# A change to a kernel

A Trainium2 kernel in raw Bass. Each change is traced through the code before it is run; then its result is given, and at the end why.

## The inputs

From the reference program:

~~~python
kernel_name = 'mk_gps_d1_gnn_r8_b77f11'
~~~

The reference program's inputs, by name, type and shape:

~~~text
x: float32 [1250, 768]
src: int32 [41250]
dst: int32 [41250]
L0_gnn_W1: float32 [768, 2048]
L0_gnn_att_src1: float32 [4, 512]
L0_gnn_att_dst1: float32 [4, 512]
L0_gnn_b1: float32 [2048]
L0_gnn_W2: float32 [2048, 768]
L0_gnn_att_src2: float32 [1, 768]
L0_gnn_att_dst2: float32 [1, 768]
L0_gnn_b2: float32 [768]
L0_mix_qkv_w: float32 [2304, 768]
L0_mix_qkv_b: float32 [2304]
L0_mix_proj_w: float32 [768, 768]
L0_mix_proj_b: float32 [768]
L0_mix_rf: float32 [256, 96]
L0_ffn_Wg: float32 [768, 4]
L0_ffn_bg: float32 [4]
L0_ffn_Wge: float32 [4, 768, 8]
L0_ffn_bge: float32 [4, 8]
L0_ffn_W1: float32 [32, 768, 384]
L0_ffn_b1: float32 [32, 384]
L0_ffn_W2: float32 [32, 384, 768]
L0_ffn_b2: float32 [32, 768]
~~~

## The kernel

This version passes the check below. Parts that the changes do not touch are left out, as marked.

~~~python
from contextlib import ExitStack
import concourse.bass as bass
from concourse import mybir
F32 = mybir.dt.float32
F16 = mybir.dt.float16
BF16 = mybir.dt.bfloat16
I32 = mybir.dt.int32
ALU = mybir.AluOpType
ACT = mybir.ActivationFunctionType
AX = mybir.AxisListType
N = 1250
NT = 10
P = N // NT
D = 768
KD = D // 128
H1 = 4
C1 = 512
F1 = H1 * C1
KF = F1 // 128
# ... lines 20 to 29 left out
NW = 40
SPLIT = 4
SLO = 314
PADNODE = NW * WIN - 1
BIG = 1.0e30
# ... lines 35 to 37 left out
NE = 32
NG = 4
EPG = NE // NG
# ... lines 41 to 49 left out
SLOPE = 0.2
PM = 112
EPS = 1e-5
class Chain:
    def __init__(self, eng, sem):
        self.eng, self.sem, self.base, self.i, self.per, self.j = eng, sem, 0, 0, 0, 0
    def start(self, i, per):
        self.base += self.j
        self.i, self.per, self.j = i, per, 0
    def end(self, count):
        assert self.j == self.per, (self.j, self.per)
        self.base += count * self.per
        self.i, self.per, self.j = 0, 0, 0
    def __call__(self, ins):
# ... lines 64 to 69 stand in the diff
    def sem(self, name):
        self.sems.append(self.nc.alloc_semaphore(name=name))
        return self.sems[-1]
    def clear(self):
        self.nc.clear_and_free_semaphores(self.sems)
        self.sems = []
        with self.nc.Block(no_gpsimd_drain=True):
            pass
def rows_dma(eng, dst, src, sem):
    eng.dma_start(dst[0:PM], src[0:PM]).then_inc(sem, 16)
    eng.dma_start(dst[PM:P], src[PM:P]).then_inc(sem, 16)
def sb(nc, st, name, shape, dt=F32):
    return st.enter_context(nc.sbuf_tensor(name, shape, dt))
def pb(nc, st, name, shape, dt=F32):
    return st.enter_context(nc.psum_tensor(name, shape, dt))
# ... lines 85 to 90 left out
def norm_phase(nc, cx, x, ident, xnT, src, dst, keyT, sloT, spans, counting, rf_dram, rfT, rf_loaded, load_next):
# ... lines 92 to 98 left out
    blank, loaded, iotas, key_ready, turned, span_ready, span_max, copied = (
        cx.sem("edge_" + s) for s in
        ("blank", "loaded", "iotas", "key_ready", "turned", "span_ready", "span_max", "copied"))
    dve_step = cx.sem("norm_dve_step")
# ... lines 103 to 110 left out
    with ExitStack() as st:
# ... lines 112 to 153 left out
        def _(pool):
# ... lines 155 to 159 left out
            pool.memset(ident[:], 0.0).then_inc(id_done, 1)
# ... lines 161 to 168 left out
            pool.partition_all_reduce(allb[:], best[:], EGP, bass.bass_isa.ReduceOp.max).then_inc(span_max, 1)
        @block.vector
        def _(dve):
# ... lines 172 to 196 left out
            def scale(g):
# ... lines 198 to 221 left out
            for g in range(EG):
                step(dve.tensor_scalar(c1[:], win[:], float(WIN - 1), rng[:, 0, g:g + 1], ALU.add, ALU.is_ge))
                step(dve.scalar_tensor_tensor(c1[:], win[:], rng[:, 1, g:g + 1], c1[:], ALU.is_le, ALU.mult))
                for e in range(2):
                    ins = dve.scalar_tensor_tensor(best[:, e, :], c1[:], row1[:, e, g:g + 1], best[:, e, :],
# ... lines 227 to 254 left out
        def _(act):
# ... lines 256 to 263 left out
            def normalise(t):
                g = [lo <= t < hi_ for lo, hi_ in GROUPS].index(True)
                act.wait_ge(scale_ready, g + 1)
                if t >= RING:
                    act.wait_ge(transposed, t - RING + 1)
                act.activation(xn[t % RING][:], xa[:, t, :], ACT.Identity, scale=rstd[:, t:t + 1],
                               bias=shift[:, t:t + 1]).then_inc(xn_ready, 1)
# ... lines 271 to 301 left out
def numerator(nc, cx, tag, half, rfT, qT, kv, attn, load_next):
    HH, A, HT = MH // 2, MD + 1, NT // 2
    feat, exped, num, num_used = (cx.sem(tag + s) for s in ("feat", "exped", "num", "num_used"))
    dve_step = cx.sem(tag + "num_step")
# ... lines 306 to 363 left out
def proj_phase(nc, cx, attn, w, w_loaded, proj_b, gnn_b2, x, xr, x_loaded, x1_dram, ident, W2, a_src2, a_dst2, wa2):
    (loaded, turned, copied_a, copied_d, projected, summed, biased) = (
        cx.sem("proj_" + s) for s in ("loaded", "turned", "copied_a", "copied_d", "projected", "summed", "biased"))
    a2_loaded, wa2_step = cx.sem("proj_a2_loaded"), cx.sem("proj_wa2_step")
    stores = [cx.sem(f"proj_stores{b}") for b in range(XR)]
    KC = 4
    w2_loaded = [cx.sem(f"proj_w2_loaded{c}") for c in range(KF // KC)]
    with ExitStack() as st:
        w2s = sb(nc, st, "proj_w2s", [128, KF, D])
        a2 = sb(nc, st, "proj_a2", [128, 2, D])
        junk = sb(nc, st, "proj_junk", [128, 2, D])
        bias = sb(nc, st, "proj_bias", [128, 2, D])
# ... lines 376 to 473 left out
def load_mix_weights(sp, half, wqkvT, qkv_b, w, brow, w_loaded, b_loaded):
    HW = D // 2
# ... lines 476 to 479 left out
def mix_half_phase(nc, cx, half, rfT, rf_loaded, xnT, ident, w, brow, w_loaded, b_loaded, attn, gnn_w1, a_src, a_dst,
                   wa, keyT, sloT, spans, counting, ct_dram, load_next):
    HH = MH // 2
    HW = HH * MD
# ... lines 484 to 496 left out
    dve_step = cx.sem(tag + "dve_step")
    a_loaded, wa_step = cx.sem(tag + "a_loaded"), cx.sem(tag + "wa_step")
    KH = KD // 2
    slice_loaded = [cx.sem(tag + f"slice_loaded{k}") for k in range(KD // 2)]
    with ExitStack() as st:
        qT = sb(nc, st, tag + "qT", [A, HH, N])
        kv = sb(nc, st, tag + "kv", [128, HH, 2, A])
        with ExitStack() as st1:
            ws = [sb(nc, st1, tag + f"w1_slice{k}", [128, F1]) for k in range(KH)]
            ab = sb(nc, st1, tag + "a", [128, 2, F1])
            junk = sb(nc, st1, tag + "junk", [128, 2, C1])
# ... lines 508 to 547 left out
            def _(dve):
# ... lines 549 to 555 left out
                with dve.register(tag + "count_turn_dve") as turn:
                    dve.reg_mov(turn, 1)
                    def window(i):
                        win = half * PER * NT + i
                        second, end = span(dve, win)
                        def rows(r):
# ... lines 562 to 577 left out
                    def attention_column(n):
# ... lines 579 to 586 left out
                        dve.tensor_tensor_reduce(out=junk[:, n % 2, :], in0=ws[k][:, hd * C1:(hd + 1) * C1],
                                                 in1=ab[:, side, hd * C1:(hd + 1) * C1], scale=1.0, scalar=0.0,
                                                 op0=ALU.mult, op1=ALU.add,
                                                 accum_out=wa[:, half * KH + k, col:col + 1]).then_inc(wa_step, 1)
                    columns = 2 * H1 * KH
                    pair = ((q_done, q_turned, q_evac, qsq, q_ready), (k_done, k_turned, k_evac, ksq, k_ready))
                    for t in range(NT):
                        for c, (done, turned, evac, squared, ready) in enumerate(pair):
                            dve.wait_ge(done, t + 1)
                            if t >= 1:
                                dve.wait_ge(turned, t)
# ... lines 598 to 619 left out
            def _(act):
# ... lines 621 to 625 left out
                for t in range(NT):
# ... lines 627 to 641 left out
                    act.activation(phik[:, 0:2, :], PH[:], ACT.Exp).then_inc(exped, 1)
                    keep_counts(PER * t + 1)
                    act.wait_ge(phi, 2 * t + 2)
                    act.activation(phik[:, 2:4, :], PH[:], ACT.Exp).then_inc(exped, 1)
            @block.tensor
            def _(pe):
                pe.sem_inc(used, RING)
# ... lines 649 to 686 left out
                with pe.register(tag + "count_turn_pe") as count:
                    pe.reg_mov(count, 1)
                    def window(i, second, end):
                        def rows(fresh):
# ... lines 691 to 709 left out
                    for t in range(NT):
# ... lines 711 to 719 left out
                        window(PER * t + 1, *span(pe, half * PER * NT + PER * t + 1))
                        features(t, 1)
                        if more:
# ... lines 723 to 729 stand in the diff
    MASK0, MAX_PER, MAX_PAIR, MT_PAIR = 1, 3, 16, 17
    J = 2 * H1
    turn_pair = lambda t: MASK0 + 4 * t // MAX_PER
# ... lines 733 to 739 left out
    rows_loaded, looped, masked, maxed, turned, copied, m_ready, m_turned, m_copied, m_stored, consts = (
        cx.sem("mask_" + s) for s in ("rows_loaded", "looped", "masked", "maxed", "turned", "copied", "m_ready",
                                      "m_turned", "m_copied", "m_stored", "consts"))
    w_loaded = [cx.sem(f"first_w_loaded{b}") for b in range(2)]
    loads = [cx.sem(f"mask_loaded{b}") for b in range(2)]
    mask_stores = [cx.sem(f"mask_mstored{b}") for b in range(2)]
# ... lines 746 to 757 stand in the diff
        large = sb(nc, st, "mask_large", [P, 1])
        big = sb(nc, st, "mask_big", [P, NT, H1])
        m = sb(nc, st, "mask_m", [P, NT, H1])
# ... lines 761 to 764 left out
        tiles = lambda bank, j, rows: bank[rows, 0:width[j] * P].rearrange("p (t d) -> p t d", d=P)
        B = lambda hd, i, j: w[hd % 2][:, i * HK:(i + 1) * HK, j * HC:(j + 1) * HC]
        S3 = xnT[:, 0:HK, TOK:N]
        C = lambda n, i, j: h[n // HT][0:P, n % HT + i * HT, j * HC:(j + 1) * HC]
        block = st.enter_context(nc.Block(no_gpsimd_drain=True))
# ... lines 770 to 776 stand in the diff
                         loads[t % 2])
            load_w(0)
            load_counts(0)
# ... lines 780 to 782 left out
            sp.dma_start(alT_dram, alT).then_inc(al_stored, 16)
            sp.wait_ge(al_stored, 16)
            for hd in range(H1):
                sp.dma_start(rows[:, hd, :], alT_dram[hd, :].partition_broadcast(128)).then_inc(rows_loaded, 16)
            for t in range(2, NT):
                sp.wait_ge(turned, 3 * (t - 1))
                sp.wait_ge(masked, t - 1)
                load_counts(t)
                if t == 5:
                    sp.wait_ge(p3_done, HT)
# ... lines 793 to 801 stand in the diff
            for hd in range(H1 - 1):
                pool.memset(h[hd][:, :, C1:C1 + 1], 1.0)
# ... lines 804 to 812 stand in the diff
                pool.wait_ge(mask_stores[b], 16 * (NT // 2))
                pool.wait_ge(c_stores[b], 16 * (NT // 2))
        @block.vector
        def _(dve):
            step = Chain(dve, dve_step)
            def loop(t):
                b = t % 2
                dve.wait_ge(loads[b], 32 * (t // 2 + 1))
                diag = ct[b][:, t * P:(t + 1) * P]
                dve.tensor_tensor(diag, diag, ident[0:P, 0:P], ALU.add).then_inc(looped, 1)
            def weight_sum(hd, i):
                W = WT[hd % 2]
                if i == 0:
# ... lines 826 to 840 stand in the diff
                if hd == 0:
                    if 1 <= t < NT - 1:
                        loop(t + 1)
                    dve.wait_ge(masked, t + 1)
                if i == 0:
# ... lines 846 to 852 stand in the diff
                first = MAX_PER * (n - MASK0)
                for i in range(first + part, first + (1 if part == 0 else MAX_PER)):
                    if 0 <= i < H1 * NT:
                        largest(i)
            def tile_of(n, add, done, i, j, bank):
# ... lines 858 to 861 left out
                dve.tensor_tensor(C(n, i, j), bank[:, 0:HC], old, ALU.add).then_inc(add, 1)
            dve.tensor_tensor(S1[:], xnT[:, 0:HK, TOK:N], xnT[:, HK:KD, TOK:N], ALU.add).then_inc(s_ready, 1)
            dve.wait_ge(s_ready, 1)
            dve.tensor_tensor(S2[:], S1[:], xnT[:, 0:HK, 0:TOK], ALU.subtract).then_inc(s_ready, 1)
# ... lines 866 to 869 left out
            dve.wait_ge(rows_done, CH)
            dve.tensor_tensor(S3, xnT[:, 0:HK, 0:TOK], S3, ALU.subtract).then_inc(s_ready, 1)
            dve.wait_ge(s_ready, 2)
# ... lines 873 to 887 stand in the diff
                    dve.wait_ge(maxed, H1 * NT)
                    dve.wait_ge(al_kept, 1)
                    step(dve.tensor_tensor(big[:], big[:], al[:, :, H1:2 * H1], ALU.add))
                    dve.scalar_tensor_tensor(m[:], big[:], SLOPE, big[:], ALU.mult, ALU.max).then_inc(m_ready, 1)
                if n == MT_PAIR:
                    for j in range(3):
                        dve.wait_ge(m_turned, j + 1)
                        dve.tensor_copy(mT[:, 4 * j * P:(4 * j + width[j]) * P], T[j][0:H1, 0:width[j] * P]
                                        ).then_inc(m_copied, 1)
        @block.scalar
        def _(act):
            def keep(n, i, j, use):
                act.wait_ge(x_done, 3 * n + use)
                act.activation(C(n, i, j), X[n % 2][:, 0:HC], ACT.Copy).then_inc(x_kept, 1)
            def make_mask(t):
                b = t % 2
                act.wait_ge(looped, t + 1)
# ... lines 905 to 911 stand in the diff
                    act.wait_ge(c_stores[b], 16 * (t // 2))
                for j in range(3):
                    act.wait_ge(turned, 3 * t + j + 1)
                    last = act.activation(co[b][:, 4 * j:4 * j + width[j], :], tiles(T[j], j, slice(0, P)), ACT.Copy)
                last.then_inc(copied, 1)
# ... lines 917 to 923 left out
            for n in range(PAIRS):
                if n == HT * (H1 - 1):
                    act.wait_ge(maxed, H1 * NT)
# ... lines 927 to 929 left out
                        make_mask(t)
                keep(n, 0, 1, 2)
                keep(n, 1, 0, 3)
# ... lines 933 to 938 stand in the diff
                for k in range(HK):
                    last = pe.matmul(bank[:, 0:HC], stationary(k), moving[:, k, :], start=fresh and k == 0,
                                     stop=k == HK - 1, skip_group_check=True)
                last.then_inc(done, 1)
            def first(n):
# ... lines 944 to 985 left out
            def turn(t):
                pe.wait_ge(looped, t + 1)
                if t == 0:
                    pe.wait_ge(al_kept, 1)
                else:
                    pe.wait_ge(copied, t)
                for j in range(3):
# ... lines 993 to 995 left out
                    last.then_inc(turned, 1)
# ... lines 997 to 1007 left out
            for n in range(PAIRS):
# ... lines 1009 to 1017 left out
                if n + 1 < PAIRS:
                    first(n + 1)
                third(n)
                if n == MAX_PAIR:
                    pe.wait_ge(copied, NT)
                    pe.wait_ge(m_ready, 1)
                    for j in range(3):
                        for t in range(width[j]):
# ... lines 1026 to 1048 stand in the diff
        oT = [sb(nc, st, f"gat1_oT{b}", [128, 4, P]) for b in range(2)]
        Z = [[pb(nc, st, f"gat1_Z{b}{j}", [P, HC + j]) for j in range(2)] for b in range(2)]
        T = [pb(nc, st, f"gat1_T{b}", [128, 4, P]) for b in range(2)]
        block = st.enter_context(nc.Block(no_gpsimd_drain=True))
        def heads(body):
            for hd in range(H1):
                body(hd, hd % 2, hd == 0, hd == H1 - 1)
        @block.sync
        def _(sp):
            sp.dma_start(brow[:], b1.partition_broadcast(128)).then_inc(b_loaded, 16)
            def load_rows(hd, b):
                sp.dma_start(rows[b][:, 0, :], alT_dram[bass.ds(hd + H1, 1), :].partition_broadcast(128)
# ... lines 1061 to 1074 stand in the diff
                    if last and t in (6, 7):
                        sp.wait_ge(stored[t - 6], (H1 - 1) * HT16 + 16)
                        sp.dma_start(first_pair[:, t - 6, :], h1T_dram[t - 6, :, :]).then_inc(first_loaded, 16)
            heads(body)
        @block.gpsimd
        def _(pool):
            pool.memset(w2[:, :, D + 2:D + 4], 0.0).then_inc(ext_ready, 1)
# ... lines 1082 to 1120 stand in the diff
                step(dve.reciprocal(rden[b][:], rden[b][:]))
                dve.scalar_tensor_tensor(o[b][:, 0:HC], Z[b][0][:], rden[b][:],
                                         brow[0:P, bass.ds(hd * C1, HC)], ALU.mult, ALU.add)
                step(dve.scalar_tensor_tensor(o[b][:, HC:C1], Z[b][1][:, 0:HC], rden[b][:],
                                              brow[0:P, bass.ds(hd * C1 + HC, HC)], ALU.mult, ALU.add))
                if not (isinstance(g, int) and g == 0):
                    dve.wait_ge(elu_ready, g)
                dve.tensor_scalar(mn[b][:], o[b][:], 0.0, None, ALU.min).then_inc(mn_ready, 1)
            def elu(hd, t):
# ... lines 1130 to 1145 stand in the diff
                        weights(hd + 1, t + 2 - NT)
                    elu(hd, t)
            heads(body)
        @block.scalar
        def _(act):
# ... lines 1151 to 1159 stand in the diff
                        exp_scores(hd, t + 2)
                    elif not last:
                        exp_scores(hd + 1, t + 2 - NT)
                    b = t % 2
                    act.wait_ge(mn_ready, hd * NT + (t + 3))
                    act.activation(mn[b][:], mn[b][:], ACT.Exp).then_inc(exp_mn, 1)
                    act.wait_ge(turned, hd * NT + (t + 3))
                    if not (first and t < 2):
                        act.wait_ge(stored[b], hd * HT16 + 16 * (t // 2))
                    act.activation(oT[b][:], T[b][:], ACT.Copy).then_inc(t_evac, 1)
                    act.wait_ge(t_evac, hd * NT + (t + 3))
# ... lines 1171 to 1173 left out
            for b in range(2):
                act.wait_ge(stored[b], H1 * HT16)
        @block.tensor
        def _(pe):
            pe.sem_inc(agg, 2)
# ... lines 1179 to 1185 stand in the diff
                        last = pe.matmul(Z[b][j][:], wt[b][:, s, :],
                                         h[hd][0:P, s, j * HC:(j + 1) * HC + j],
                                         start=(s == 0), stop=(s == NT - 1))
                last.then_inc(agg, 1)
            def turn(hd, t):
                b, g = t % 2, hd * NT + t
                pe.wait_ge(elu_ready, g + 1)
                pe.wait_ge(t_evac, g + 1)
                for f in range(4):
                    last = pe.transpose(T[b][:, f, :], o[b][:, f * 128:(f + 1) * 128], ident[0:P, 0:P])
                last.then_inc(turned, 1)
# ... lines 1197 to 1205 left out
def load_second_weights(eng, c, W2, w, w_loaded):
    KC, HW = 4, D // 2
    for j in range(2):
        eng.dma_start(w[:, c * KC:(c + 1) * KC, j * (HW + 2):j * (HW + 2) + HW],
                      W2[c * KC * 128:(c + 1) * KC * 128, j * HW:(j + 1) * HW].rearrange("(k p) n -> p k n", p=128)
                      ).then_inc(w_loaded, 16)
def gat2_project_phase(nc, cx, w, w_loaded, ext_ready, h1T_dram, s_dram, mask_dram, ident, h2, al2T_dram, m2T_dram,
                       x1_dram, x1_all, x1, x_loaded, rows_t, rows_loaded, first_pair, first_loaded, scratch, c_dram,
                       rows_m, u, e0, wt0, cnt0, m_loaded, e_ready, exp_done, w_ready, c_loaded):
    KH, HT, HW = KF // 2, NT // 2, D // 2
    W = HW + 2
    PART = KH * P
    in_loaded = [first_loaded, cx.sem("gat2p_in1")]
# ... lines 1219 to 1226 left out
    turned, copied, stored = (cx.sem("gat2p_" + s) for s in ("turned", "copied", "stored"))
    row_loaded, mask_loaded, maxed, m_ready, m_turned, m_copied, m_stored = (
        cx.sem("gat2m_" + s) for s in
        ("row_loaded", "mask_loaded", "maxed", "m_ready", "m_turned", "m_copied", "m_stored"))
    dve_step = cx.sem("gat2m_step")
    with ExitStack() as st:
        junk = sb(nc, st, "gat2p_junk", [P, N])
# ... lines 1234 to 1247 left out
        B = lambda i, j: w[:, i * KH:(i + 1) * KH, j * W:(j + 1) * W]
# ... lines 1249 to 1254 left out
        def _(sp):
# ... lines 1256 to 1285 left out
            sp.wait_ge(maxed, NT)
# ... lines 1287 to 1295 left out
        def _(dve):
            step = Chain(dve, dve_step)
            def row_sums(n):
# ... lines 1299 to 1304 left out
                dve.tensor_tensor(A(n, 1, 0), A(n, 0, 0), A(n, 1, 0), ALU.subtract).then_inc(s3_ready, 1)
            def row_sums_kept(n):
                dve.wait_ge(s1_kept, 16 * (n + 1))
                dve.tensor_tensor(S, S, A(n, 0, 0), ALU.subtract).then_inc(s2_ready, 1)
            def last_sum(n):
                dve.wait_ge(s2_ready, n + 1)
                dve.wait_ge(p2_done, n + 1)
                dve.tensor_tensor(A(n, 0, 1), A(n, 0, 1), S, ALU.subtract).then_inc(s4_ready, 1)
            def tile_of(n, add, done, i, j, bank, old, kept_before):
# ... lines 1314 to 1316 left out
                dve.tensor_tensor(C(n, i, j), bank[:, 0:W], old, ALU.add).then_inc(add, 1)
# ... lines 1318 to 1410 left out
        def _(pe):
# ... lines 1412 to 1416 left out
            def first(n):
# ... lines 1418 to 1480 left out
class Steps:
    def __init__(self, eng, sem):
        self.eng, self.sem, self.n = eng, sem, 0
# ... lines 1484 to 1489 left out
def gat2_route_phase(nc, cx, al2, rows_m, u, e0, wt0, cnt0, e_ready, exp_done, w_ready, c_loaded, c_dram, h2, x1, x_loaded, rows_t, rows_loaded, wg, wge, bg, bge, xn2_dram,
                     out, ident, b2s, b2_loaded, b2_dram, comb, cT, codes, posm, etab, offs, total, ntile, tstart,
                     load_experts, out_stored, spare):
    BATCHES = ((0, 4), (4, 7), (7, 10))
# ... lines 1494 to 1496 left out
    TG = NT * NG
    CW = [384, 385]
    CONSTS = 10
    agg, summed, dve_step = (cx.sem("gat2_" + s) for s in ("agg", "summed", "dve_step"))
    (stats_done, sqrt_done, scale_ready, xn_ready, turned, t_evac, w_loaded, lg_done, lg_added, zeroed, zstored) = (
        cx.sem("rn_" + s) for s in
        ("stats_done", "sqrt_done", "scale_ready", "xn_ready", "turned", "t_evac", "w_loaded", "lg_done", "lg_added",
         "zeroed", "zstored"))
# ... lines 1505 to 1510 left out
    with ExitStack() as st:
        e = [e0, sb(nc, st, "gat2_e1", [P, NT, P])[:]]
        wt = [wt0, sb(nc, st, "gat2_wt1", [P, NT, P])[:]]
        cnt = [cnt0, sb(nc, st, "gat2_cnt1", [P, NT, P])[:]]
# ... lines 1515 to 1542 left out
        rest = sb(nc, st, "rt_rest", [P, TG, EPG])
# ... lines 1544 to 1628 left out
            def step(ins):
                steps.after(steps.put(ins))
            def scores(t):
                b = t % 2
                dve.wait_ge(e_ready, t)
                step(dve.tensor_tensor(u, al2[:, :, 0:1].to_broadcast([P, NT, P]),
                                       rows_t[0:P, t * P:(t + 1) * P].unsqueeze(1).to_broadcast([P, NT, P]), ALU.add))
                step(dve.scalar_tensor_tensor(u, u, SLOPE, u, ALU.mult, ALU.max))
                if t >= 2:
                    dve.wait_ge(w_ready, t - 1)
                dve.tensor_tensor(e[b], u, rows_m[0:P, t * P:(t + 1) * P].unsqueeze(1).to_broadcast([P, NT, P]),
                                  ALU.subtract).then_inc(e_ready, 1)
            def weights(t):
                b = t % 2
                dve.wait_ge(exp_done, t + 1)
                dve.wait_ge(c_loaded[b], 32 * (t // 2 + 1))
                if t >= 2:
                    dve.wait_ge(agg, t - 1)
                dve.tensor_tensor(wt[b], e[b], cnt[b], ALU.mult).then_inc(w_ready, 1)
# ... lines 1648 to 1667 left out
            def logits(t):
                if t == 0:
                    dve.wait_ge(w_loaded, 64)
                dve.wait_ge(lg_done, t + 1)
                dve.tensor_tensor(gl[:, t, :], LG[:, 0:NG], brow[0:P, 0:NG], ALU.add)
                dve.tensor_tensor(el[:, t * NG:(t + 1) * NG, :].rearrange("p g e -> p (g e)"), LG[:, NG:L],
                                  brow[0:P, NG:L], ALU.add).then_inc(lg_added, 1)
# ... lines 1675 to 1821 left out
            def exp_scores(t):
                act.wait_ge(e_ready, t + 1)
                act.activation(e[t % 2], e[t % 2], ACT.Exp).then_inc(exp_done, 1)
# ... lines 1825 to 1827 left out
            def normalise(t):
                act.wait_ge(scale_ready, t + 1)
                if t >= 2:
                    act.wait_ge(turned, use_of(t - 2) + 1)
                    act.wait_ge(xn_stored[t % 2], 32 * (t // 2))
                act.activation(xn[t % 2][:], x1[:, t, :], ACT.Identity, scale=rstd[:, t:t + 1],
                               bias=shift[:, t:t + 1]).then_inc(xn_ready, 1)
# ... lines 1835 to 1895 left out
            def logits(t):
                pe.wait_ge(t_evac, use_of(t) + 1)
                if t == 0:
                    pe.wait_ge(w_loaded, 64)
                if t >= 1:
                    pe.wait_ge(lg_added, t)
                given[0] += 1
                for k in range(KD):
                    last = pe.matmul(LG, xT[t % 2][:, k, :], w[:, k, :], start=(k == 0),
                                     stop=(k == KD - 1))
                last.then_inc(lg_done, 1)
# ... lines 1907 to 1973 left out
def load_expert(eng, W1, W2, weights, w_loaded, e, b):
    w1, w2 = weights
    eng.dma_start(w1[b], W1[e, :, :, :].rearrange("o p k n -> p (o k) n")).then_inc(w_loaded[b], 16)
    eng.dma_start(w2[b], W2[e, :, :, :].rearrange("o p k n -> p (o k) n")).then_inc(w_loaded[b], 16)
def expert_phase(nc, cx, W1, W2, weights, early, b1T, w_loaded, b1_loaded, xn2_dram, out, out_stored, x1, comb, cT, b2s,
# ... lines 1979 to 1987 left out
    LATE = 7
    UNITS = [((7, 8), 0), ((7, 8), 1), ((9,), 0), ((9,), 1)]
    w1, w2 = weights
    SLOTS = 4
    with ExitStack() as st:
# ... lines 1993 to 2062 left out
        def _(dve):
            def find(n):
                first = isinstance(n, int) and n == 0
# ... lines 2066 to 2118 left out
        def _(act):
# ... lines 2120 to 2122 left out
            def first(n):
# ... lines 2124 to 2149 left out
        def _(pe):
# ... lines 2151 to 2159 left out
            def turn_x(n):
# ... lines 2161 to 2164 left out
                for half, turned in enumerate((x_half, x_turned)):
# ... lines 2166 to 2168 left out
                    last.then_inc(turned, 1)
            def first(n, b):
# ... lines 2171 to 2187 left out
            def bias(n):
# ... lines 2189 to 2193 left out
                for m, t in enumerate(members):
                    rows = slice((t - LATE) * NE, (t - LATE + 1) * NE)
# ... lines 2196 to 2198 left out
            pe.transpose(PH[0][0:NE * (NT - LATE), 0:P], comb[:, LATE * NG:NT * NG, :].rearrange("p a e -> p (a e)"),
                         ident[0:P, 0:P]).then_inc(gates_turned, 1)
# ... lines 2201 to 2229 left out
def build(nc, ins, out):
    x = ins["x"]
    dram = lambda name, *shape: nc.dram_tensor(name, shape, F32).ap()
    with ExitStack() as st:
        cx = Ctx(nc)
        x1_dram = dram("x1_dram", N, D)
        alT_dram = dram("alT_dram", 2 * H1, N)
        mT_dram = dram("mT_dram", H1, N)
        al2T_dram = dram("al2T_dram", 2, N)
        m2T_dram = dram("m2T_dram", 1, N)
        ct_dram = dram("ct_dram", NW * 128, SLO)
        c_dram = dram("c_dram", NT, P, N)
        mask_dram = nc.dram_tensor("mask_dram", (NT, P, N), BF16).ap()
        h1T_dram = dram("h1T_dram", NT, 128, KF * P)
        s_dram = dram("s_dram", NT // 2, 128, KF * P)
        ident = sb(nc, st, "ident", [128, 128])
        wa2 = sb(nc, st, "gnn_wa2", [128, KF, 2])
        wa = sb(nc, st, "gnn_wa", [128, KD, 2 * H1])
        with ExitStack() as st1:
            st_x = ExitStack()
            xnT = st_x.enter_context(nc.sbuf_tensor("xnT", [128, KD, N], F32, side="right"))
            with ExitStack() as st2:
# ... lines 2252 to 2276 left out
                for half in range(2):
                    mix_half_phase(nc, cx, half, rfT, rf_loaded, xnT, ident, w_qkv, b_qkv, mix_loaded, mix_b_loaded,
                                   attn, ins["L0_gnn_W1"], ins["L0_gnn_att_src1"], ins["L0_gnn_att_dst1"], wa, keyT,
                                   sloT, spans, counting, ct_dram, load_half(1) if half == 0 else load_proj)
                proj_phase(nc, cx, attn, w_proj, proj_loaded, ins["L0_mix_proj_b"], ins["L0_gnn_b2"], x, xr,
                           xr_loaded, x1_dram, ident, ins["L0_gnn_W2"], ins["L0_gnn_att_src2"], ins["L0_gnn_att_dst2"], wa2)
            cx.clear()
# ... lines 2284 to 2292 stand in the diff
            w2 = shared[:].rearrange("p (k n) -> p k n", n=D + 4)
# ... lines 2294 to 2300 stand in the diff
        codes = sb(nc, st, "codes", [P, NT, NE, 6], BF16)
        posm = sb(nc, st, "posm", [P, NT, NE])
        etab = sb(nc, st, "etab", [1, NTAB], I32)
# ... lines 2304 to 2318 left out
        def load_experts(eng):
            eng.dma_start(b1T[:], ins["L0_ffn_b1"]).then_inc(b1_loaded, 16)
# ... lines 2321 to 2323 left out
        with ExitStack() as st1:
# ... lines 2325 to 2330 left out
            rows_loaded = cx.sem("gat2_rows_loaded")
            m_loaded, e_ready, exp_done, w_ready = (
                cx.sem("gat2_" + s) for s in ("m_loaded", "e_ready", "exp_done", "w_ready"))
            c_loaded = [cx.sem(f"gat2_c_loaded{b}") for b in range(2)]
# ... lines 2335 to 2348 left out
def kernel(**inputs):
# ... lines 2350 to 2353 left out
    ins = {k: nc.dram_tensor(f"in_{k}", a.shape, mybir.dt.from_np(a.dtype), kind="ExternalInput").ap()
# ... lines 2355 to 2359 left out
~~~

## The check

Each version is built for the chip and then run in the instruction-level simulator with its race detector on. The run must end, and the outputs must be finite and agree with the reference within bounds. A version can fail by a data race, a semaphore race, a deadlock, NaN or inf, wrong values, a read of memory that it has not written, or a refusal by the build. The simulator fills memory that was never written with NaN and refuses most reads of bytes that still belong to an earlier tile.

## Change 1, to the kernel above

~~~diff
--- before.py
+++ after.py
@@ -64,6 +64,17 @@
         self.j += 1
         ins.then_inc(self.sem, 1)
         self.eng.wait_ge(self.sem, self.i * self.per + (self.base + self.j))
+class FirstWeights:
+    def __init__(self, cx, wide, rest):
+        square = lambda a: a.rearrange("p (t d) -> p t d", d=P)
+        self.rows = [wide[:, 0:2 * N].rearrange("p (r n) -> p r n", n=N)]
+        self.cnt = [square(wide[0:P, (2 + b) * N:(3 + b) * N]) for b in range(2)]
+        self.u = square(wide[0:P, 4 * N:5 * N])
+        self.e = [square(rest[0:P, b * N:(b + 1) * N]) for b in range(2)]
+        self.wt = [square(rest[0:P, (2 + b) * N:(3 + b) * N]) for b in range(2)]
+        self.e_ready, self.exp_done, self.w_ready = (cx.sem("gat1_" + s) for s in ("e_ready", "exp_done", "w_ready"))
+        self.rows_loaded = [cx.sem(f"gat1_rows_loaded{b}") for b in range(2)]
+        self.c_loaded = [cx.sem(f"gat1_c_loaded{b}") for b in range(2)]
 class Ctx:
     def __init__(self, nc):
         self.nc, self.sems = nc, []
@@ -723,7 +734,8 @@
                             gemm(2, t + 1, v_done, v_evac)
                         keys_values(t, not more)
         numerator(nc, cx, tag, half, rfT, qT, kv, attn, load_next)
-def first_layer_phase(nc, cx, W1, xnT, wa, ident, al, alT_dram, ct_dram, c_dram, mask_dram, mT_dram, h):
+def first_layer_phase(nc, cx, W1, xnT, wa, ident, al, alT_dram, ct_dram, c_dram, mask_dram, mT_dram, h,
+                      space, gat):
     HC, HK, HT = C1 // 2, KD // 2, NT // 2
     PAIRS = H1 * HT
     TOK = HT * P
@@ -746,12 +758,15 @@
     c_stores = [cx.sem(f"mask_cstored{b}") for b in range(2)]
     dve_step, al_kept = cx.sem("mask_step"), cx.sem("first_al_kept")
     with ExitStack() as st:
-        w = [sb(nc, st, f"gnn_w1_{b}", [128, KD, C1]) for b in range(2)]
+        wide, rest = space
+        w = [rest[:, 0:KD * C1].rearrange("p (k n) -> p k n", n=C1), sb(nc, st, "gnn_w1_1", [128, KD, C1])[:]]
         S1, S2, S4 = (sb(nc, st, f"first_S{i}", [128, HK, TOK]) for i in (1, 2, 4))
-        WT = [[sb(nc, st, f"first_W{b}{i}", [128, HK, HC]) for i in (1, 2, 4)] for b in range(2)]
-        ct = [sb(nc, st, f"mask_ct{b}", [P, N]) for b in range(2)]
-        mk = [sb(nc, st, f"mask_mk{b}", [P, N], BF16) for b in range(2)]
-        co = [sb(nc, st, f"mask_co{b}", [P, NT, P]) for b in range(2)]
+        WT = [[rest[:, KD * C1 + i * HK * HC:KD * C1 + (i + 1) * HK * HC].rearrange("p (k n) -> p k n", n=HC)
+               for i in range(3)],
+              [sb(nc, st, f"first_W1{i}", [128, HK, HC])[:] for i in (1, 2, 4)]]
+        ct = [wide[0:P, b * N:(b + 1) * N] for b in range(2)]
+        co = [wide[0:P, (2 + b) * N:(3 + b) * N].rearrange("p (t d) -> p t d", d=P) for b in range(2)]
+        mk = [wide[0:P, 4 * N + b * (N // 2):4 * N + (b + 1) * (N // 2)].bitcast(BF16) for b in range(2)]
         junk = sb(nc, st, "mask_junk", [P, N])
         alT, mT = junk[0:J, :], junk[0:H1, :]
         rows = h[H1 - 1][:].rearrange("p t c -> p (t c)")[:, 0:H1 * N].rearrange("p (h n) -> p h n", n=N)
@@ -770,7 +785,7 @@
         @block.sync
         def _(sp):
             def load_w(hd):
-                sp.dma_start(w[hd % 2][:], W1.rearrange("(k p) n -> p k n", p=128)[:, :, hd * C1:(hd + 1) * C1]
+                sp.dma_start(w[hd % 2], W1.rearrange("(k p) n -> p k n", p=128)[:, :, hd * C1:(hd + 1) * C1]
                              ).then_inc(w_loaded[hd % 2], 16)
             def load_counts(t):
                 rows_dma(sp, ct[t % 2], ct_dram.rearrange("(d a) s -> d (a s)", a=SPLIT)[t * P:(t + 1) * P, 0:N],
@@ -793,9 +808,18 @@
                     load_w(2)
             sp.wait_ge(p3_done, 2 * HT)
             load_w(3)
+            sp.wait_ge(maxed, H1 * NT)
+            sp.wait_ge(copied, NT)
+            sp.dma_start(gat.rows[0][:, 0, :], alT_dram[H1, :].partition_broadcast(128)).then_inc(gat.rows_loaded[0], 16)
+            for t in range(2):
+                sp.wait_ge(c_stores[t], 16 * (NT // 2))
+            sp.wait_ge(mask_stores[0], 16 * (NT // 2))
+            for t in range(2):
+                rows_dma(sp, gat.cnt[t], c_dram[t, :, :].rearrange("p (t d) -> p t d", d=P), gat.c_loaded[t])
             sp.wait_ge(m_copied, 3)
             sp.dma_start(mT_dram, mT).then_inc(m_stored, 16)
             sp.wait_ge(m_stored, 16)
+            sp.dma_start(gat.rows[0][:, 1, :], mT_dram[0, :].partition_broadcast(128)).then_inc(gat.rows_loaded[0], 16)
         @block.gpsimd
         def _(pool):
             pool.memset(large[:], BIG).then_inc(consts, 1)
@@ -804,9 +828,9 @@
             for t in range(NT):
                 b = t % 2
                 pool.wait_ge(masked, t + 1)
-                pool.dma_start(mask_dram[t, :, :], mk[b][:]).then_inc(mask_stores[b], 16)
+                pool.dma_start(mask_dram[t, :, :], mk[b]).then_inc(mask_stores[b], 16)
                 pool.wait_ge(copied, t + 1)
-                pool.dma_start(c_dram[t, :, :], co[b][:].rearrange("p t d -> p (t d)")).then_inc(c_stores[b], 16)
+                pool.dma_start(c_dram[t, :, :], co[b].rearrange("p t d -> p (t d)")).then_inc(c_stores[b], 16)
             pool.wait_ge(maxed, H1 * NT)
             pool.memset(h[H1 - 1][:, :, C1:C1 + 1], 1.0)
             for b in range(2):
@@ -826,15 +850,15 @@
                     dve.wait_ge(w_loaded[hd % 2], 16 * (hd // 2 + 1))
                     if hd >= 2:
                         dve.wait_ge(p3_done, HT * (hd - 1))
-                    ins = dve.tensor_tensor(W[0][:], B(hd, 0, 1), B(hd, 0, 0), ALU.subtract)
+                    ins = dve.tensor_tensor(W[0], B(hd, 0, 1), B(hd, 0, 0), ALU.subtract)
                 elif i == 1:
                     dve.wait_ge(t_ready, 4 * hd + 1)
-                    ins = dve.tensor_tensor(W[1][:], B(hd, 1, 1), W[0][:], ALU.subtract)
+                    ins = dve.tensor_tensor(W[1], B(hd, 1, 1), W[0], ALU.subtract)
                 elif i == 2:
                     ins = dve.tensor_tensor(B(hd, 0, 1), B(hd, 1, 1), B(hd, 0, 1), ALU.subtract)
                 else:
                     dve.wait_ge(t_ready, 4 * hd + 2)
-                    ins = dve.tensor_tensor(W[2][:], B(hd, 1, 0), W[1][:], ALU.subtract)
+                    ins = dve.tensor_tensor(W[2], B(hd, 1, 0), W[1], ALU.subtract)
                 ins.then_inc(t_ready, 1)
             def largest(i):
                 t, hd = i // H1, i % H1
@@ -846,7 +870,7 @@
                     dve.wait_ge(rows_loaded, 64)
                 else:
                     dve.wait_ge(maxed, i)
-                dve.tensor_tensor_reduce(out=junk[:], in0=rows[0:P, hd, :], in1=mk[t % 2][:], scale=1.0,
+                dve.tensor_tensor_reduce(out=junk[:], in0=rows[0:P, hd, :], in1=mk[t % 2], scale=1.0,
                                          scalar=-3.0e38, op0=ALU.subtract, op1=ALU.max,
                                          accum_out=big[:, t, hd:hd + 1]).then_inc(maxed, 1)
             def some_largest(n, part):
@@ -873,15 +897,42 @@
             dve.tensor_tensor(S4[:], xnT[:, HK:KD, 0:TOK], S2[:], ALU.subtract).then_inc(s_ready, 1)
             dve.wait_ge(al_turned, 1)
             dve.tensor_copy(al[:], T[0][0:P, 0:NT * J].rearrange("p (t j) -> p t j", j=J)).then_inc(al_kept, 1)
+            def logits(t):
+                step(dve.tensor_tensor(gat.u, al[:, :, 0:1].to_broadcast([P, NT, P]),
+                                       gat.rows[0][0:P, 0:1, t * P:(t + 1) * P].to_broadcast([P, NT, P]), ALU.add))
+                step(dve.scalar_tensor_tensor(gat.u, gat.u, SLOPE, gat.u, ALU.mult, ALU.max))
+            def scores(t):
+                dve.tensor_tensor(gat.e[t], gat.u, gat.rows[0][0:P, 1:2, t * P:(t + 1) * P].to_broadcast([P, NT, P]),
+                                  ALU.subtract).then_inc(gat.e_ready, 1)
+            def weights(t):
+                dve.wait_ge(gat.exp_done, t + 1)
+                dve.wait_ge(gat.c_loaded[t], 32)
+                dve.tensor_tensor(gat.wt[t], gat.e[t], gat.cnt[t], ALU.mult).then_inc(gat.w_ready, 1)
             for n in range(PAIRS):
                 hd, i = n // HT, n % HT
                 tile_of(n, c11, p2_done, 0, 0, Y2)
                 some_largest(n, 0)
+                if n == PAIRS - 1:
+                    dve.wait_ge(gat.e_ready, 1)
+                    logits(1)
+                    scores(1)
                 tile_of(n, c22, p5_done, 1, 1, Y5)
                 dve.wait_ge(c22, n + 1)
                 tile_of(n, c21, p4_done, 1, 0, Y4)
                 some_largest(n, 1)
+                if n == PAIRS - 2:
+                    for b in range(2):
+                        dve.wait_ge(mask_stores[b], 16 * (NT // 2))
+                    dve.wait_ge(al_kept, 1)
+                    dve.wait_ge(gat.rows_loaded[0], 32)
+                    logits(0)
+                if n == PAIRS - 1:
+                    weights(0)
                 tile_of(n, c12, p3_done, 0, 1, Y5)
+                if n == PAIRS - 2:
+                    scores(0)
+                if n == PAIRS - 1:
+                    weights(1)
                 if i >= 1 and hd + 1 < H1:
                     weight_sum(hd + 1, i - 1)
                 if n == MAX_PAIR - 1:
@@ -905,7 +956,7 @@
                 if t >= 2:
                     act.wait_ge(maxed, H1 * (t - 1))
                     act.wait_ge(mask_stores[b], 16 * (t // 2))
-                act.activation(mk[b][:], ct[b][:], ACT.Relu, scale=-BIG, bias=large[:]).then_inc(masked, 1)
+                act.activation(mk[b], ct[b], ACT.Relu, scale=-BIG, bias=large[:]).then_inc(masked, 1)
             def keep_counts(t):
                 b = t % 2
                 if t >= 2:
@@ -933,6 +984,10 @@
                 for t in range(NT):
                     if turn_pair(t) == n:
                         keep_counts(t)
+                if n == PAIRS - 1:
+                    for t in range(2):
+                        act.wait_ge(gat.e_ready, t + 1)
+                        act.activation(gat.e[t], gat.e[t], ACT.Exp).then_inc(gat.exp_done, 1)
         @block.tensor
         def _(pe):
             def product(bank, stationary, moving, fresh, done):
@@ -1026,23 +1081,18 @@
                             last = pe.transpose(T[j][0:H1, t * P:(t + 1) * P], m[:, 4 * j + t, :], ident[0:P, 0:P])
                         last.then_inc(m_turned, 1)
 def gat1_phase(nc, cx, b1, h, al, alT_dram, mT_dram, c_dram, h1T_dram, ident, W2, wa2, w2, w2_loaded, ext_ready,
-               first_pair, first_loaded):
-    (e_ready, exp_done, w_ready, agg, mn_ready, exp_mn, elu_ready, turned, t_evac, dve_step, b_loaded) = (
+               first_pair, first_loaded, gat):
+    agg, mn_ready, exp_mn, elu_ready, turned, t_evac, dve_step, b_loaded = (
         cx.sem("gat1_" + s) for s in
-        ("e_ready", "exp_done", "w_ready", "agg", "mn_ready", "exp_mn", "elu_ready", "turned", "t_evac", "dve_step",
-         "b_loaded"))
-    rows_loaded = [cx.sem(f"gat1_rows_loaded{b}") for b in range(2)]
-    c_loaded = [cx.sem(f"gat1_c_loaded{b}") for b in range(2)]
+        ("agg", "mn_ready", "exp_mn", "elu_ready", "turned", "t_evac", "dve_step", "b_loaded"))
+    e_ready, exp_done, w_ready, rows_loaded, c_loaded = gat.e_ready, gat.exp_done, gat.w_ready, gat.rows_loaded, gat.c_loaded
+    u, e, wt, cnt = gat.u, gat.e, gat.wt, gat.cnt
     stored = [cx.sem(f"gat1_stored{b}") for b in range(2)]
     HC = C1 // 2
     HT16 = 16 * NT // 2
     with ExitStack() as st:
         brow = sb(nc, st, "gat1_brow", [128, F1])
-        rows = [sb(nc, st, f"gat1_rows{b}", [128, 2, N]) for b in range(2)]
-        u = sb(nc, st, "gat1_u", [P, NT, P])
-        e = [sb(nc, st, f"gat1_e{b}", [P, NT, P]) for b in range(2)]
-        wt = [sb(nc, st, f"gat1_wt{b}", [P, NT, P]) for b in range(2)]
-        cnt = [sb(nc, st, f"gat1_cnt{b}", [P, NT, P]) for b in range(2)]
+        rows = [gat.rows[0], sb(nc, st, "gat1_rows1", [128, 2, N])[:]]
         rden = [sb(nc, st, f"gat1_rden{b}", [P, 1]) for b in range(2)]
         o = [sb(nc, st, f"gat1_o{b}", [P, C1]) for b in range(2)]
         mn = [sb(nc, st, f"gat1_mn{b}", [P, C1]) for b in range(2)]
@@ -1061,14 +1111,13 @@
                              ).then_inc(rows_loaded[b], 16)
                 sp.dma_start(rows[b][:, 1, :], mT_dram[bass.ds(hd, 1), :].partition_broadcast(128)
                              ).then_inc(rows_loaded[b], 16)
-            load_rows(0, 0)
             def body(hd, b, first, last):
                 if not last:
                     if not first:
                         sp.wait_ge(e_ready, hd * NT)
                     load_rows(hd + 1, 1 - b)
-                for t in range(NT):
-                    sp.wait_ge(w_ready, hd * NT + (t + 1))
+                for t in range(2 if first else 0, NT):
+                    sp.wait_ge(w_ready, hd * NT + (t - 1))
                     rows_dma(sp, cnt[t % 2], c_dram[t, :, :].rearrange("p (t d) -> p t d", d=P), c_loaded[t % 2])
                     if first and t % 2 == 1 and t // 2 < KF // 4:
                         load_second_weights(sp, t // 2, W2, w2, w2_loaded)
@@ -1082,39 +1131,28 @@
             pool.tensor_copy(w2[:, :, D // 2:D // 2 + 2], wa2[:]).then_inc(ext_ready, 1)
         @block.vector
         def _(dve):
-            def steps(before):
-                made = [0]
-                def step(ins):
-                    made[0] += 1
-                    ins.then_inc(dve_step, 1)
-                    dve.wait_ge(dve_step, before + made[0])
-                return step
-            STEPS = 5
-            for freed in (w_ready, mn_ready):
-                dve.sem_inc(freed, 2)
+            step = Chain(dve, dve_step)
+            dve.sem_inc(mn_ready, 2)
             dve.wait_ge(b_loaded, 16)
             def scores(hd, t, hb):
                 b, g = t % 2, hd * NT + t
-                step = steps(2 * g if isinstance(g, int) and g < 2 else g * STEPS - 6)
                 if t == 0:
                     dve.wait_ge(rows_loaded[hb], (hd - hb) * 16 + 32)
-                if not (isinstance(g, int) and g == 0):
-                    dve.wait_ge(e_ready, g)
-                step(dve.tensor_tensor(u[:], al[:, :, bass.ds(hd, 1)].to_broadcast([P, NT, P]),
+                dve.wait_ge(e_ready, g)
+                step(dve.tensor_tensor(u, al[:, :, bass.ds(hd, 1)].to_broadcast([P, NT, P]),
                                        rows[hb][0:P, 0:1, t * P:(t + 1) * P].to_broadcast([P, NT, P]), ALU.add))
-                step(dve.scalar_tensor_tensor(u[:], u[:], SLOPE, u[:], ALU.mult, ALU.max))
-                dve.wait_ge(w_ready, g + 1)
-                dve.tensor_tensor(e[b][:], u[:], rows[hb][0:P, 1:2, t * P:(t + 1) * P].to_broadcast([P, NT, P]),
+                step(dve.scalar_tensor_tensor(u, u, SLOPE, u, ALU.mult, ALU.max))
+                dve.wait_ge(w_ready, g - 1)
+                dve.tensor_tensor(e[b], u, rows[hb][0:P, 1:2, t * P:(t + 1) * P].to_broadcast([P, NT, P]),
                                   ALU.subtract).then_inc(e_ready, 1)
             def weights(hd, t):
                 b, g = t % 2, hd * NT + t
                 dve.wait_ge(exp_done, g + 1)
                 dve.wait_ge(c_loaded[b], hd * (2 * HT16) + 32 * (t // 2 + 1))
                 dve.wait_ge(agg, g + 1)
-                dve.tensor_tensor(wt[b][:], e[b][:], cnt[b][:], ALU.mult).then_inc(w_ready, 1)
-            def normalise(hd, t, left):
+                dve.tensor_tensor(wt[b], e[b], cnt[b], ALU.mult).then_inc(w_ready, 1)
+            def normalise(hd, t):
                 b, g = t % 2, hd * NT + t
-                step = steps(g * STEPS + (6, 4, 2)[left])
                 dve.wait_ge(agg, g + 3)
                 dve.wait_ge(turned, g + 1)
                 step(dve.tensor_scalar(rden[b][:], Z[b][1][:, HC:HC + 1], 1e-16, None, ALU.add))
@@ -1130,16 +1168,13 @@
                 b, g = t % 2, hd * NT + t
                 dve.wait_ge(exp_mn, g + 1)
                 dve.scalar_tensor_tensor(o[b][:], mn[b][:], -1.0, o[b][:], ALU.add, ALU.max).then_inc(elu_ready, 1)
-            for t in range(2):
-                scores(0, t, 0)
-                weights(0, t)
             def body(hd, hb, first, last):
                 for t in range(NT):
                     if t + 2 < NT:
                         scores(hd, t + 2, hb)
                     elif not last:
                         scores(hd + 1, t + 2 - NT, 1 - hb)
-                    normalise(hd, t, max(0, t + 3 - NT) if last else 0)
+                    normalise(hd, t)
                     if t + 2 < NT:
                         weights(hd, t + 2)
                     elif not last:
@@ -1151,9 +1186,7 @@
             act.sem_inc(t_evac, 2)
             def exp_scores(hd, t):
                 act.wait_ge(e_ready, hd * NT + (t + 1))
-                act.activation(e[t % 2][:], e[t % 2][:], ACT.Exp).then_inc(exp_done, 1)
-            exp_scores(0, 0)
-            exp_scores(0, 1)
+                act.activation(e[t % 2], e[t % 2], ACT.Exp).then_inc(exp_done, 1)
             def body(hd, hb, first, last):
                 for t in range(NT):
                     if t + 2 < NT:
@@ -1179,7 +1212,7 @@
             pe.sem_inc(turned, 2)
             def aggregate(hd, t):
                 b, g = t % 2, hd * NT + t
-                pe.wait_ge(w_ready, g + 3)
+                pe.wait_ge(w_ready, g + 1)
                 pe.wait_ge(mn_ready, g + 1)
                 for j in range(2):
                     for s in range(NT):
@@ -2284,9 +2317,11 @@
             al = sb(nc, st, "al", [P, NT, 2 * H1])
             h = [sb(nc, st if hd == 0 else st1, f"h_head{hd}", [128, NT, C1 + 1]) for hd in range(H1)]
             h0 = h[0][:].rearrange("p t c -> p (t c)")
+            wide, rest = sb(nc, st1, "first_wide", [128, 5 * N]), sb(nc, st1, "first_rest", [128, KD * C1 * 7 // 4])
+            gat = FirstWeights(Ctx(nc), wide[:], rest[:])
             first_pair = h0[:, 0:2 * KF * P].rearrange("p (i n) -> p i n", i=2)
             first_layer_phase(nc, cx, ins["L0_gnn_W1"], xnT, wa, ident, al, alT_dram, ct_dram, c_dram, mask_dram,
-                              mT_dram, h)
+                              mT_dram, h, (wide[:], rest[:]), gat)
             cx.clear()
             st_x.close()
             shared = st.enter_context(nc.sbuf_tensor("w2_and_experts", [128, KF * (D + 4)], F32, side="right"))
@@ -2294,7 +2329,7 @@
             w2_loaded, ext_ready, first_loaded = (
                 cx.sem("gat2p_" + s) for s in ("w_loaded", "ext_ready", "first_loaded"))
             gat1_phase(nc, cx, ins["L0_gnn_b1"], h, al, alT_dram, mT_dram, c_dram, h1T_dram, ident, ins["L0_gnn_W2"],
-                       wa2, w2, w2_loaded, ext_ready, first_pair, first_loaded)
+                       wa2, w2, w2_loaded, ext_ready, first_pair, first_loaded, gat)
         x1_all = sb(nc, st, "x1", [128, NT, D])
         x1 = x1_all[0:P]
         x1_loaded = cx.sem("x1_loaded")
~~~

### Trace

1. The diff, hunk by hunk.
 - `FirstWeights` carves views of `wide` and `rest` and makes 7 semaphores.
 - The `first_layer_phase` signature gains `space, gat`.
 - `w[0]` and `WT[0]` move into `rest`; `ct`, `co` and `mk` move into `wide`.
 - SP: new loads of `gat.rows[0]` and `gat.cnt` at the tail.
 - Pool, `weight_sum`, `largest` and the mask code: `[:]` is dropped.
 - DVE: `logits`, `scores` and `weights` for tiles 0 and 1 at pairs 18 and 19.
 - ACT: two exps at pair 19.
 - gat1: buffers come from `gat`; SP loses `load_rows(0, 0)` and starts its loop at 2 for the first head; thresholds on `w_ready` drop by 2; `Chain` replaces `steps`; prologues are removed.
 - `build`: allocates `wide` and `rest`, passes `gat`.

2. Layout. N=1250, P=125, KD=6, C1=512. `wide` is 6250 floats: `ct` at 0..2500, `co` at 2500..5000, `mk` at 5000..6250 as two pieces of 625 floats, which are 1250 BF16 each. `rest` is 6*512*7/4=5376 floats: `w[0]` at 0..3072, three `WT[0]` of 768 ending at 5376. The gat views: rows over `ct`, cnt over `co`, u over `mk`, e at 0..2500 and wt at 2500..5000 of `rest`. All ranges fit.

3. Space in gat1, in bytes. ident, wa2, wa and al: 512+128+192+320=1152. h: 4*20520=82080. shared: 16*772*4=49408. wide+rest: 25000+21504=46504. brow 8192, rows1 10000, rden 8, o 4096, mn 4096, oT 4000. Total 209536 against about 208 KiB. It fits with about 3,300 to spare. The first phase keeps its sum: 24576+18432+25000=68008 before, and 46504+12288+9216=68008 now.

4. Is `ct` still read when rows arrive? SP waits `maxed` 40, which implies every mask was made, and `copied` 10, which implies every transpose of `ct`. Row 1 comes after `m_stored` 16. DVE waits `gat.rows_loaded[0]` 32, the full count of both loads. This closes.

5. Is `co` overwritten under its stores? SP waits `c_stores[t]` at 80 for both t before either cnt load, and the same wait proves that `c_dram[0]` and `c_dram[1]` landed. For `mk` under u, DVE waits `mask_stores[b]` 80 for both, and its own reads ended with `maxed` 40, awaited at pair 15. Both close.

6. e and wt over `w[0]` and `WT[0]`: these serve heads 0 and 2. Head 2 ends at pair 14, and the first write is `scores(0)` at pair 18, after DVE has waited for later PE products. Head 3 uses `w[1]` and `WT[1]`. Closed on the printed lines.

7. Could pairs 18 and 19 deadlock? SP gets `m_copied` 3 from DVE at pair 17, before DVE waits for rows at 18. At pair 19 DVE issues `scores(1)` early, then stops in `weights(0)` for `exp_done` 1. ACT reaches the exps after `keep(n, 1, 0, 3)`, whose result belongs to `c21`, already issued by DVE before `weights(0)`. No cycle appears; the PE lines that set `x_done` are left out. Reuse of u by `logits(1)` is covered by `gat.e_ready` 1.

8. Counters carried into gat1. `gat` has its own `Ctx(nc)`, so `cx.clear()` leaves e_ready=2, exp_done=2, w_ready=2. `scores` for g=2 waits e_ready 2 and w_ready 1, meaning weights of g=0 are done. `aggregate` waits w_ready g+1: 1 for g=0. At g=39 it waits 40, and 40 weights are made. `c_loaded[0]`: 32 from before, and t=2 waits 64; after head 0 it holds 160, so head 1 t=0 waits 192. `rows_loaded[0]` for head 2: 2*16+32=64, and 32+32 arrive. All agree. `Chain` with i=0 counts 1, 2, 3 in the order of the unrolled Python `heads`, so its waits match as well.

9. The SP loop in gat1: `for t in range(2 if first else 0, NT)`. For the first head t is 2..9. The wait `hd * NT + (t - 1)` at t=2 is 1, which protects cnt[0] after `weights(0)`. But the same body holds `if first and t % 2 == 1 and t // 2 < KF // 4: load_second_weights(sp, t // 2, W2, w2, w2_loaded)`. KF=16, so the bound is 4. Formerly t=1, 3, 5, 7 loaded chunks 0, 1, 2, 3. What is loaded now?
   - t=1: not visited, so chunk 0 is not loaded.
   - t=3, 5, 7: chunks 1, 2, 3.
   - t=9: 9//2=4 fails the bound.
   - heads 1 to 3: `first` is False.

10. Is chunk 0 loaded elsewhere in the change? The removed `load_rows(0, 0)` and the new SP tail of the first phase touch only rows and cnt. `w2` is a view of `shared`, allocated only after the first phase. No added line calls `load_second_weights`. So `w2[:, 0:4, ...]` gets only its extension columns from Pool, and `w2_loaded` reaches 3*2*16=96 where the passing kernel reached 128.

11. What follows in `gat2_project_phase`? It takes `w` and `w_loaded`; `B(i, j)` with KH=8 covers chunks 0 and 1 for i=0, chunks 2 and 3 for i=1. The lines that wait are left out. All eight DMAs share one semaphore, and the Trainium skill's DMA page states that only the full count shows which bytes landed, so a sound consumer waits 128. With 96 that wait is never met. A smaller threshold, such as 64, would instead pass and read the unwritten chunk 0.

12. Weighing. The aliasing and the semaphore counts close. The missing chunk is certain on every schedule. With the total wait it should show as an endless wait in the second layer's projection; a read of unwritten weights is the lesser possibility. The forecast is a hang.

Verdict before the run: it deadlocks (chance of passing: 3 in 100).

### Result

The version deadlocked.

~~~text
DeadlockException: Deadlock detected!
simulate(): machine quiescent with 24 timeline(s) still parked — deadlock:
  core 0 I-23691: parked on SemWait { wait: SyncWait { sync_type: semaphore, id: 148, ant_name: Some("gat2p_x_done"), wait_mode: sem_ge_imm, wait_value: Some(3), wait_reg: None }, receive_overhead_ns: 0 }
  core 0 I-23768: parked on SemWait { wait: SyncWait { sync_type: semaphore, id: 140, ant_name: Some("gat2p_s1_ready"), wait_mode: sem_ge_imm, wait_value: Some(1), wait_reg: None }, receive_overhead_ns: 8 }
  core 0 I-23791: parked on SemWait { wait: SyncWait { sync_type: semaphore, id: 107, ant_name: Some("gat2p_w_loaded"), wait_mode: sem_ge_imm, wait_value: Some(128), wait_reg: None }, receive_overhead_ns: 7 }
  core 0 I-23954: parked on SemWait { wait: SyncWait { sync_type: semaphore, id: 148, ant_name: Some("gat2p_x_done"), wait_mode: sem_ge_imm, wait_value: Some(1), wait_reg: None }, receive_overhead_ns: 8 }
[cut]
~~~

## Trying a fix

Steps 9 to 11 found this fault. The parked wait on `gat2p_w_loaded` for 128 is the full-count wait of step 11, held at 96; the printed `gat2p_x_done` and `gat2p_s1_ready` waits likely follow from it. The message is cut. Chunk 0 must be loaded once in the first head.

~~~diff
--- before.py
+++ after.py
@@ -1117,4 +1117,6 @@
                         sp.wait_ge(e_ready, hd * NT)
                     load_rows(hd + 1, 1 - b)
+                if first:
+                    load_second_weights(sp, 0, W2, w2, w2_loaded)
                 for t in range(2 if first else 0, NT):
                     sp.wait_ge(w_ready, hd * NT + (t - 1))
~~~

Head 0 now issues chunk 0 once and the loop issues chunks 1, 2 and 3, so eight DMAs bring `w2_loaded` to 128. The destination columns are disjoint from those that Pool fills, `shared` exists by then, and no space is added. The remaining risk is a fault that the deadlock hid, such as wrong values or the seven semaphores of `gat` that are never cleared. The printed counts and aliasing close, so that risk weighs little. Chance of passing: 90 in 100.

The patched version passed the check.

The patched version passed, so the eight weight DMAs meet the total wait; it was not run on a chip. The patch cures the fault, because the missing bytes are loaded as well as counted. It gives up nothing that the change set out to do. The link from the `gat2p_x_done` and `gat2p_s1_ready` waits to this one remains a reading of left-out lines.

## Why change 1 failed

The rule comes from the code: a side job that runs on one value of a loop index is lost when the loop no longer visits that value, while its consumer still waits for the full count. Before the change the loop started at 0, so t = 1 supplied chunk 0. A chip would be harmed too: the printed code shows no other increment for that wait, and the Trainium skill's page on debugging hangs lists an unsatisfiable semaphore wait as a cause.

The trace in hindsight. The forecast was right. Steps 9 and 10 decided it, and both hold. The message confirms the wait for 128 that step 11 inferred without seeing the waiting line, and so settles its doubt between a hang and a read of unwritten weights. The space sum in step 3 recounts to 209536 bytes, and the carried counts in step 8 agree with the code.

Step 7 rested partly on left-out PE lines and step 6 on unseen waits. The failing run got as far as the second layer's waits, and the patched version, with the same aliasing and early scores, passed the check.

To carry over. When a change keeps a loop from visiting some of its index values, list every side job that those trips carried, under an index guard or not, and recount what it supplies against what its consumer waits for.
